# A change to a kernel

A Trainium2 kernel in Tile for eight cores. Each change is traced through the code before it is run; then its result is given, and at the end why.

## The inputs

From the reference program:

~~~python
kernel_name = 'mk_flamingo_gated_d1_seqx_r4_6d0349'
~~~

The reference program's inputs, by name, type and shape, before any split over the cores:

~~~text
x: bfloat16 [4, 512, 256]
ctx_1024: bfloat16 [4, 1024, 256]
g_xattn: bfloat16 [1]
g_ffn: bfloat16 [1]
L0_xattn_Wq: bfloat16 [256, 256]
L0_xattn_bq: bfloat16 [256]
L0_xattn_Wk: bfloat16 [256, 256]
L0_xattn_bk: bfloat16 [256]
L0_xattn_Wv: bfloat16 [256, 256]
L0_xattn_bv: bfloat16 [256]
L0_xattn_Wo: bfloat16 [256, 256]
L0_xattn_bo: bfloat16 [256]
L0_ffn_gate_w: bfloat16 [256, 8]
L0_ffn_gate_b: bfloat16 [8]
L0_ffn_sw1: bfloat16 [1, 256, 512]
L0_ffn_sb1: bfloat16 [1, 512]
L0_ffn_sw2: bfloat16 [1, 256, 256]
L0_ffn_sb2: bfloat16 [1, 256]
L0_ffn_rw1: bfloat16 [8, 256, 512]
L0_ffn_rb1: bfloat16 [8, 512]
L0_ffn_rw2: bfloat16 [8, 256, 256]
L0_ffn_rb2: bfloat16 [8, 256]
~~~

## The kernel

This version passes the check below.

~~~python
import numpy as np
import concourse.bass as bass
from concourse import mybir
from concourse.libnrt import (
    PhysicalAddress,
    get_dma_mask_from_physical,
    logical_to_physical_core_id,
)
BF = mybir.dt.bfloat16
FP = mybir.dt.float32
FR = mybir.dt.float32r
HF = mybir.dt.float16
AF = mybir.ActivationFunctionType
ALU = mybir.AluOpType
P = 128
NE = 9
def input_shard_spec():
    return {
        "x": (("core_a", "core_b"), "hbm", None),
        "ctx_1024": (("core_a", "core_b"), None, None),
    }
def kernel(tc, ins, outs):
    nc = tc.nc
    out = outs[0].rearrange("b s d -> (b s) d")
    with (
        tc.tile_pool(name="const", bufs=1) as cp,
        tc.tile_pool(name="work", bufs=2) as wp,
        tc.tile_pool(name="ptp", bufs=4) as ptp,
        tc.tile_pool(name="ps_o", bufs=1, space=bass.MemoryType.PSUM) as ps_o,
        tc.tile_pool(name="ps_w", bufs=3, space=bass.MemoryType.PSUM) as ps_w,
        tc.manual_schedule(),
    ):
        body(tc, nc, ins, out, cp, wp, ptp, ps_o, ps_w)
def body(tc, nc, ins, out, cp, wp, ptp, ps_o, ps_w):
    ps_s = None
    def bank(shape, dt=FP):
        return ps_w.tile(shape, dt, tag="w", name="w")
    def const(shape, dt, name):
        return cp.tile(shape, dt, name=name)
    row = lambda n: ins[n].rearrange("(a b) -> a b", a=1)
    half = lambda n: ins[n].rearrange("(c p) d -> p c d", p=P)
    x_sb = const([P, 2, 256], BF, "x_sb")
    wq = const([P, 2, 256], BF, "wq")
    wT = {n: const([P, 2, 256], BF, "wT_" + n) for n in ("Wk", "Wq", "Wv", "Wo")}
    ctxT = const([P, 2, 1024], BF, "ctxT")
    xs = ins["x"][0].rearrange("(h p) d -> p h d", p=P)
    ctx = ins["ctx_1024"][0]
    tload = nc.sync.dma_start_transpose
    nc.sync.dma_start(out=x_sb[:, 0, :], in_=xs[:, 0, :])
    nc.scalar.dma_start(out=wq[:], in_=half("L0_xattn_Wq"))
    tload(out=wT["Wk"][:], in_=ins["L0_xattn_Wk"][:, :])
    tload(out=ctxT[:, :, 0:256], in_=ctx[0:256, :])
    tload(out=wT["Wv"][:], in_=ins["L0_xattn_Wv"][:, :])
    tload(out=ctxT[:, :, 256:512], in_=ctx[256:512, :])
    tload(out=ctxT[:, :, 512:1024], in_=ctx[512:1024, :])
    nc.sync.dma_start(out=x_sb[:, 1, :], in_=xs[:, 1, :])
    tload(out=wT["Wo"][:], in_=ins["L0_xattn_Wo"][:, :])
    gts = const([P, 2], BF, "gts")
    nc.scalar.dma_start(out=gts[:, 0:1], in_=row("g_xattn").to_broadcast([P, 1]))
    nc.scalar.preload_act_table(AF.Exp)
    ident32 = const([P, P], FP, "ident32")
    ident = const([P, P], BF, "ident")
    identh = const([P, P], HF, "identh")
    hm8 = const([P, 8], FP, "hm8")
    hm = const([P, 4], FP, "hm")
    nc.gpsimd.memset(ident32[:], 1.0)
    nc.gpsimd.affine_select(out=ident32[:], in_=ident32[:], compare_op=ALU.is_equal, fill=0.0, base=0, pattern=[[-1, P]], channel_multiplier=1)
    idle = const([P, 512], BF, "idle")
    nc.vector.memset(idle[:], 0.0)
    brow = const([P, 4, 256], BF, "brow")
    nc.vector.memset(brow[:], 0.0)
    nc.gpsimd.dma_start(out=brow[0:1, 0, :], in_=row("L0_xattn_bq"))
    nc.gpsimd.dma_start(out=brow[0:1, 1, :], in_=row("L0_xattn_bv"))
    nc.gpsimd.memset(hm8[:], 1.0)
    nc.gpsimd.affine_select(out=hm8[:], in_=hm8[:], compare_op=ALU.is_ge, fill=0.0, base=0, pattern=[[-16, 8]], channel_multiplier=1)
    nc.gpsimd.affine_select(out=hm8[:], in_=hm8[:], compare_op=ALU.is_ge, fill=0.0, base=15, pattern=[[16, 8]], channel_multiplier=-1)
    mhalf = const([P, 1], FP, "mhalf")
    nc.vector.memset(mhalf[:], -0.5)
    ebase = const([P, 8], FP, "ebase")
    nc.vector.memset(ebase[:], float(np.e))
    nc.vector.tensor_copy(ident[:], ident32[:])
    nc.vector.tensor_copy(identh[:], ident32[:])
    V = const([P, 8, 16, 17], HF, "V")
    nc.vector.memset(V[:, :, :, 16:17], 1.0)
    b1_pad = const([P, 512], BF, "b1_pad")
    b2_pad = const([P, 256], BF, "b2_pad")
    nc.vector.memset(b1_pad[:], 0.0)
    nc.vector.memset(b2_pad[:], 0.0)
    one0 = lambda n: ident[:, 0:1].to_broadcast([P, n])
    one0h = lambda n: identh[:, 0:1].to_broadcast([P, n])
    b1r = const([P, NE, P], BF, "b1r")
    bot = const([P, 256], HF, "bot")
    cst = const([P, 256], FR, "cst")
    oneR = const([P, P], FR, "oneR")
    gatew = const([P, 2, 8], BF, "gatew")
    w1 = const([P, 2, NE, 512], BF, "w1")
    w2 = const([P, 2, NE, 256], BF, "w2")
    nc.sync.dma_start(out=brow[0:1, 2, :], in_=row("L0_xattn_bo"))
    nc.sync.dma_start(out=gts[:, 1:2], in_=row("g_ffn").to_broadcast([P, 1]))
    nc.sync.dma_start(out=brow[0:1, 3, 0:8], in_=row("L0_ffn_gate_b"))
    nc.sync.dma_start(out=gatew[:], in_=ins["L0_ffn_gate_w"].rearrange("(c p) e -> p c e", p=P))
    nc.sync.dma_start(out=b1_pad[0:8, :], in_=ins["L0_ffn_rb1"][:, :])
    nc.sync.dma_start(out=b1_pad[8:9, :], in_=ins["L0_ffn_sb1"][:, :])
    nc.sync.dma_start(out=b2_pad[0:8, :], in_=ins["L0_ffn_rb2"][:, :])
    nc.sync.dma_start(out=b2_pad[8:9, :], in_=ins["L0_ffn_sb2"][:, :])
    for c in range(2):
        nc.sync.dma_start(out=w1[:, c, 8, :], in_=ins["L0_ffn_sw1"][0][c * P:(c + 1) * P, :])
    for c in range(2):
        nc.sync.dma_start(out=w1[:, c, 0:8, :], in_=ins["L0_ffn_rw1"][:, c * P:(c + 1) * P, :].rearrange("e p f -> p e f"))
    for c in range(2):
        nc.sync.dma_start(out=w2[:, c, 8, :], in_=ins["L0_ffn_sw2"][0][c * P:(c + 1) * P, :])
        nc.sync.dma_start(out=w2[:, c, 0:8, :], in_=ins["L0_ffn_rw2"][:, c * P:(c + 1) * P, :].rearrange("e p f -> p e f"))
    def norm_a(src, safe=False):
        st = wp.tile([P, 6], FP, tag="st", name="st")
        mv = wp.tile([P, 2], FP, tag="mv", name="mv")
        ve = wp.tile([P, 1], FP, tag="ve", name="ve")
        rs = wp.tile([P, 1], FP, tag="rs", name="rs")
        nc.vector.bn_stats(st[:], src)
        nc.vector.bn_aggr(mv[:], st[:])
        nc.vector.tensor_scalar(ve[:], mv[:, 1:2], 1e-5, None, op0=ALU.add)
        if safe:
            nc.scalar.activation(rs[:], ve[:], AF.Sqrt)
            nc.vector.reciprocal(rs[:], rs[:])
        else:
            nc.gpsimd.tensor_tensor(rs[:], ve[:], mhalf[:], op=ALU.pow)
        return mv, rs
    def norm_b(src, dst, mr):
        nc.vector.tensor_scalar(dst, src, mr[0][:, 0:1], mr[1][:], op0=ALU.subtract, op1=ALU.mult)
    woR = wT["Wo"]
    KT = const([P, 2, 1024], HF, "KT")
    QX = const([P, 2, 4, P], HF, "QX")
    QX1 = const([P, 2, 8, P], HF, "QX1")
    xn = const([P, 2, 256], HF, "xn")
    xnT = const([P, 2, 2, P], HF, "xnT")
    def t_wq():
        pt = bank([P, 2, 256], BF)
        for o in range(2):
            for c in range(2):
                nc.tensor.transpose(pt[:, c, o * P:(o + 1) * P], wq[:, o, c * P:(c + 1) * P], ident[:])
        ac_copy(wT["Wq"][:], pt[:])
    Nx = {}
    def t_x(h):
        Nx[h] = norm_a(x_sb[:, h, :])
    def t_x1(h):
        norm_b(x_sb[:, h, :], xn[:, h, :], Nx[h])
    def t_x2(h):
        pt = bank([P, 2, P], HF)
        for c in range(2):
            nc.tensor.transpose(pt[:, c, :], xn[:, h, c * P:(c + 1) * P], identh[:])
        nc.vector.tensor_copy(xnT[:, h, :, :], pt[:])
    def proj_k(m, k0, k1, copy):
        n = (k1 - k0) * P
        pk = bank([P, n])
        for c in range(2):
            nc.tensor.matmul(pk[:], lhsT=wT["Wk"][:, c, m * P:(m + 1) * P], rhs=ctxT[:, c, k0 * P:k1 * P], start=c == 0, stop=c == 1)
        copy(KT[:, m, k0 * P:k1 * P], pk[:])
    Qp = {}
    def proj_q(m, hv, key=0):
        pq = Qp[m, hv, key] = bank([P, P])
        nc.tensor.matmul(pq[:], lhsT=brow[:, 0, m * P:(m + 1) * P], rhs=one0(P), start=True, stop=False)
        for c in range(2):
            nc.tensor.matmul(pq[:], lhsT=wT["Wq"][:, c, m * P:(m + 1) * P], rhs=xnT[:, hv, c, :], start=False, stop=c == 1)
    def expand_q(m, h0, h1, key=0):
        n = h1 - h0
        nc.vector.tensor_tensor(
            QX[:, m, h0:h1, :], Qp[m, 0, key][:].unsqueeze(1).to_broadcast([P, n, P]),
            hm[:, h0:h1].unsqueeze(2).to_broadcast([P, n, P]), op=ALU.mult)
    def expand_act(m, hs, key):
        for h in hs:
            nc.scalar.activation(QX[:, m, h, :], Qp[m, 0, key][:], AF.Copy, scale=hm[:, h:h + 1])
    def expand_q1(m):
        nc.vector.tensor_tensor(
            QX1[:, m, :, :], Qp[m, 1, 0][:].unsqueeze(1).to_broadcast([P, 8, P]),
            hm8[:].unsqueeze(2).to_broadcast([P, 8, P]), op=ALU.mult)
    def proj_v(kt):
        pv = bank([P, 256])
        for c in range(2):
            nc.tensor.matmul(pv[:], lhsT=ctxT[:, c, kt * P:(kt + 1) * P], rhs=wT["Wv"][:, c, :], start=c == 0, stop=c == 1)
        nc.vector.tensor_scalar(
            V[:, kt, :, 0:16], pv[:].rearrange("p (h d) -> p h d", d=16), tg[:, 0:1], None, op0=ALU.mult)
    def order(g):
        hv, r = divmod(g, 16)
        four, r = divmod(r, 8)
        m, i = divmod(r, 4)
        return hv, m, 4 * four + i
    Sb, Pb, Ob = {}, {}, {}
    def score(g):
        hv, m, kt = order(g)
        S = Sb[g] = ps_s.tile([P, 2, 4, P], FP, tag="S", name="S")
        for i in range(2):
            if 16 <= g <= 25:
                nc.tensor.matmul(S[:, i, :, :], lhsT=KT[:, m, kt * P:(kt + 1) * P], rhs=QX1[:, m, 4 * i:4 * i + 4, :], start=True, stop=True)
            else:
                r = slice(64 * i, 64 * i + 64)
                nc.tensor.matmul(S[:, i, :, :], lhsT=KT[r, m, kt * P:(kt + 1) * P], rhs=QX1[r, m, 4 * i:4 * i + 4, :] if hv else QX[r, m, :, :], start=True, stop=True, tile_position=(64 * i, 0))
    def expo(g):
        Pb[g] = ptp.tile([P, 8, P], BF, tag="pt", name="pt")
        nc.scalar.activation(Pb[g][:], Sb.pop(g)[:].rearrange("p a b q -> p (a b) q"), AF.Exp, scale=0.25)
    def pv(g):
        hv, m, kt = order(g)
        if g % 16 == 0:
            Ob[hv] = ps_o.tile([P, 16, 17], FP, tag="O", name="O")
        O, pt = Ob[hv], Pb.pop(g)
        for h in range(8):
            head = m * 8 + h
            nc.tensor.matmul(O[:, head, :], lhsT=pt[:, h, :], rhs=V[:, kt, head, :], start=g % 16 == 0 and h == 0, stop=kt == 7, skip_group_check=True)
    tg = const([P, 2], FP, "tg")
    D = [dict() for _ in range(2)]
    dv_copy = nc.vector.tensor_copy
    ac_copy = nc.scalar.copy
    b1c = const([P, 4, NE], FP, "b1c")
    bvB = const([P, 2, P], HF, "bvB")
    def bias_cols():
        pb = bank([P, 4, NE])
        for f in range(4):
            nc.tensor.matmul(pb[:, f, :], lhsT=b1_pad[:, f * P:(f + 1) * P], rhs=ident[:, 0:NE], start=True, stop=True)
        nc.vector.tensor_copy(b1c[:], pb[:])
        pv_ = bank([P, 2, P])
        for c in range(2):
            nc.tensor.matmul(pv_[:, c, :], lhsT=brow[:, 1, c * P:(c + 1) * P], rhs=one0(P), start=True, stop=True)
        nc.vector.tensor_scalar(bvB[:], pv_[:], tg[:, 0:1], None, op0=ALU.mult)
        nc.vector.tensor_scalar(bot[:], brow[:, 2, :], tg[:, 0:1], None, op0=ALU.mult)
    def out_bias():
        pc = bank([P, 256])
        nc.tensor.matmul(pc[:], lhsT=one0h(P), rhs=bot[:], start=True, stop=False)
        for c in range(2):
            nc.tensor.matmul(pc[:], lhsT=bvB[:, c, :], rhs=woR[:, c, :], start=False, stop=c == 1)
        nc.vector.tensor_copy(cst[:], pc[:])
        nc.vector.tensor_copy(oneR[:], ident32[:, 0:1].to_broadcast([P, P]))
    okt = const([P, 2, 16], BF, "okt")
    cnt = const([1, 1], mybir.dt.int32, "cnt")
    def check_a(hv):
        rc = D[hv]["rc"]
        lo = wp.tile([P, 16], BF, tag="lo", name="lo")
        hi = wp.tile([P, 16], BF, tag="hi", name="hi")
        nc.gpsimd.tensor_scalar(lo[:], rc[:], 1e-30, None, op0=ALU.is_ge)
        nc.gpsimd.tensor_scalar(hi[:], rc[:], 1e30, None, op0=ALU.is_le)
        nc.gpsimd.tensor_tensor(okt[:, hv, :], lo[:], hi[:], op=ALU.mult)
    def check_b():
        pk = bank([1, 32])
        nc.tensor.matmul(pk[:], lhsT=V[:, 0, 0, 16:17], rhs=okt[:].rearrange("p a h -> p (a h)"), start=True, stop=True)
        sm = wp.tile([1, 1], FP, tag="cn", name="cn")
        nc.vector.tensor_reduce(sm[:], pk[:], axis=mybir.AxisListType.X, op=ALU.add)
        nc.vector.tensor_copy(cnt[:], sm[:])
        nc.vector.tensor_scalar(pack[0:1, 512:513], sm[:], 4095.5, None, op0=ALU.is_lt)
    def out_a(hv):
        O = Ob[hv]
        rc = D[hv]["rc"] = wp.tile([P, 16], FP, tag="rc", name="rc")
        nc.vector.reciprocal(rc[:], O[:, :, 16])
        at = D[hv]["at"] = wp.tile([P, 16, 16], HF, tag="at", name="at")
        nc.vector.tensor_tensor(at[:], O[:, :, 0:16], rc[:].unsqueeze(2).to_broadcast([P, 16, 16]), op=ALU.mult)
    def out_b(hv, pa=None):
        pa = bank([P, 2, P], HF) if pa is None else pa
        for c in range(2):
            nc.tensor.transpose(pa[:, c, :], D[hv]["at"][:, 8 * c:8 * c + 8, :].rearrange("p h d -> p (h d)"), identh[:])
        aT = D[hv]["aT"] = wp.tile([P, 2, P], HF, tag="aT", name="aT")
        dv_copy(aT[:], pa[:])
    def out_c0(hv, po=None):
        po = D[hv]["po"] = bank([P, 256]) if po is None else po
        nc.tensor.matmul(po[:], lhsT=ident[:], rhs=x_sb[:, hv, :], start=True, stop=False)
        nc.tensor.matmul(po[:], lhsT=oneR[:], rhs=cst[:], start=False, stop=False)
    def out_c(hv):
        po = D[hv]["po"]
        for c in range(2):
            nc.tensor.matmul(po[:], lhsT=D[hv]["aT"][:, c, :], rhs=woR[:, c, :], start=False, stop=c == 1)
    def out_x(hv, copy):
        D[hv]["x1"] = wp.tile([P, 256], FP, tag="x1", name="x1")
        copy(D[hv]["x1"][:], D[hv]["po"][:])
    def out_n(hv, src="x1", safe=False):
        D[hv]["mr"] = norm_a(D[hv][src][:], safe)
    def out_c2(hv, src="x1"):
        xn2 = D[hv]["xn2"] = wp.tile([P, 256], FP, tag="xn2", name="xn2")
        norm_b(D[hv][src][:], xn2[:], D[hv]["mr"])
    def out_d(hv, names, copies, px=None):
        px = bank([P, 2, P]) if px is None else px
        for c in range(2):
            nc.tensor.transpose(px[:, c, :], D[hv]["xn2"][:, c * P:(c + 1) * P], ident32[:])
        for n, copy in zip(names, copies):
            D[hv][n] = wp.tile([P, 2, P], FR if n == "xR" else HF, tag=n, name=n)
            copy(D[hv][n][:], px[:])
    def gate_a(hv, safe=False, between=(), more=(), pre=None):
        xR = D[hv]["xR"]
        lg = bank([P, 8])
        nc.tensor.matmul(lg[:], lhsT=one0(P), rhs=brow[:, 3, 0:8], start=True, stop=False)
        for c in range(2):
            for f in between[2 * c:2 * c + 2]:
                f()
            nc.tensor.matmul(lg[:], lhsT=xR[:, c, :], rhs=gateR[:, c, :], start=False, stop=c == 1)
        if pre:
            pre()
        more = list(more)
        other = lambda: more.pop(0)() if more else None
        m8 = wp.tile([P, 8], FP, tag="m8", name="m8")
        nc.vector.max(m8[:], lg[:])
        other()
        ld = wp.tile([P, 8], FP, tag="ld", name="ld")
        nc.vector.tensor_scalar(ld[:], lg[:], m8[:, 0:1], None, op0=ALU.subtract)
        ex = wp.tile([P, 8], FP, tag="ex", name="ex")
        if safe:
            nc.scalar.activation(ex[:], ld[:], AF.Exp)
        elif hv:
            nc.scalar.activation(ex[:], ld[:], AF.Tanh, scale=0.5)
        else:
            nc.gpsimd.tensor_tensor(ex[:], ebase[:], ld[:], op=ALU.pow)
        mk = wp.tile([P, 8], FP, tag="mk", name="mk")
        ix = wp.tile([P, 8], mybir.dt.uint32, tag="ix", name="ix")
        nc.vector.max_index(ix[:], m8[:], lg[:])
        other()
        fx = wp.tile([P, 2], FP, tag="fx", name="fx")
        nc.vector.tensor_copy(fx[:], ix[:, 0:2])
        other()
        nc.vector.tensor_scalar(mk[:], iota8[:], fx[:, 0:1], None, op0=ALU.is_equal)
        other()
        nc.vector.scalar_tensor_tensor(mk[:], iota8[:], fx[:, 1:2], mk[:], op0=ALU.is_equal, op1=ALU.add)
        D[hv].update(ex=ex, mk=mk)
    def gate_b(hv, safe=False, more=()):
        ex, mk = D[hv]["ex"], D[hv]["mk"]
        more = list(more)
        other = lambda: more.pop(0)() if more else None
        if hv and not safe:
            de = wp.tile([P, 8], FP, tag="de", name="de")
            nc.vector.tensor_scalar(de[:], ex[:], -1.0, 1.0, op0=ALU.mult, op1=ALU.add)
            other()
            nc.vector.reciprocal(de[:], de[:])
            other()
            nc.vector.scalar_tensor_tensor(ex[:], ex[:], 1.0, de[:], op0=ALU.add, op1=ALU.mult)
            other()
        sm = wp.tile([P, 1], FP, tag="sm", name="sm")
        nc.vector.tensor_reduce(sm[:], ex[:], axis=mybir.AxisListType.X, op=ALU.add)
        other()
        rm = wp.tile([P, 1], FP, tag="rm", name="rm")
        nc.vector.reciprocal(rm[:], sm[:])
        other()
        cw = cws[hv]
        nc.vector.scalar_tensor_tensor(cw[:, 0:8], ex[:], rm[:], mk[:], op0=ALU.mult, op1=ALU.mult)
    def gate_c(hv, q):
        cw = cws[hv]
        if q == 0:
            D[hv]["cwB"] = wp.tile([P, 8, P], BF, tag="cwB", name="cwB")
        pb = bank([P, 4, P])
        for e in range(4):
            nc.tensor.matmul(pb[:, e, :], lhsT=cw[:, 4 * q + e:4 * q + e + 1].to_broadcast([P, P]), rhs=ident[:], start=True, stop=True)
        (ac_copy if hv else dv_copy)(D[hv]["cwB"][:, 4 * q:4 * q + 4, :], pb[:])
    def gate_d(hv):
        pw = bank([NE, P], BF)
        nc.tensor.transpose(pw[:], cws[hv][:], ident[:])
        nc.vector.tensor_copy(cwT[hv][0:NE, :], pw[:])
    cws = [const([P, NE], BF, "cw%d" % i) for i in range(2)]
    cwT = [const([P, P], BF, "cwT%d" % i) for i in range(2)]
    H = [const([P, NE, 2, P], BF, "H%d" % i) for i in range(2)]
    yo0 = const([P, 256], BF, "yo0")
    AB = {}
    def up_part(e, hv, lo, hi, bias):
        ab, x = AB[e, hv], D[hv]["xT"]
        if bias:
            nc.tensor.matmul(ab[:, lo:hi, :], lhsT=b1r[:, e, :], rhs=ident[:, lo:hi].unsqueeze(2).to_broadcast([P, hi - lo, P]), start=True, stop=False, skip_group_check=True)
        for f in range(lo, hi):
            for c in range(2):
                nc.tensor.matmul(ab[:, f, :], lhsT=w1[:, c, e, f * P:(f + 1) * P], rhs=x[:, c, :], start=not bias and c == 0, stop=c == 1, skip_group_check=True)
    def chunks(e, hv, ab):
        AB[e, hv] = ab
        return [lambda f=f: up_part(e, hv, f, f + 1, False) for f in range(4)]
    def up_a(e, hv, ab=None, bias=True):
        AB[e, hv] = bank([P, 4, P]) if ab is None else ab
        up_part(e, hv, 0, 2, bias)
    def up_b(e, hv, bias=False):
        up_part(e, hv, 2, 4, bias)
    def up(e, hv, ab=None):
        AB[e, hv] = bank([P, 4, P]) if ab is None else ab
        up_part(e, hv, 0, 4, True)
    def act_0(e, hv):
        sg = D[hv]["sg", e] = wp.tile([P, 2, P], BF, tag="sg", name="sg")
        th = wp.tile([P, 2, P], BF, tag="th", name="th")
        nc.scalar.activation(th[:], AB[e, hv][:, 0:2, :], AF.Tanh, scale=0.5)
        nc.gpsimd.tensor_scalar(sg[:], th[:], 0.5, 0.5, op0=ALU.mult, op1=ALU.add)
    def act_1(e, hv):
        if e < 8:
            sg = D[hv]["sg", e]
            cb = D[hv]["cwB"][:, e:e + 1, :].to_broadcast([P, 2, P])
            nc.vector.tensor_tensor(sg[:], sg[:], cb, op=ALU.mult)
    def act_2(e, hv):
        ss = D[hv]["ss", e] = wp.tile([P, 2, P], BF, tag="ss", name="ss")
        nc.vector.tensor_tensor(ss[:], AB[e, hv][:, 0:2, :], D[hv]["sg", e][:], op=ALU.mult)
    def act_3(e, hv):
        value(e, hv, D[hv]["ss", e], False)
    def value(e, hv, by, biased):
        ab = AB.pop((e, hv))
        if biased:
            nc.vector.tensor_tensor(H[hv][:, e], ab[:, 2:4, :], by[:], op=ALU.mult)
        else:
            for f in range(2):
                nc.vector.scalar_tensor_tensor(H[hv][:, e, f, :], ab[:, 2 + f, :], b1c[:, 2 + f, e:e + 1], by[:, f, :], op0=ALU.add, op1=ALU.mult)
    def act_s(e, hv, n=2):
        ab = AB[e, hv]
        sg = D[hv]["sg", e] = wp.tile([P, 2, P], BF, tag="sgs", name="sg", bufs=4)
        if n == 0:
            nc.scalar.activation(sg[:], ab[:, 0:2, :], AF.Silu)
        for f in range(n):
            nc.scalar.activation(sg[:, f, :], ab[:, f, :], AF.Silu, bias=b1c[:, f, e:e + 1])
    def act_v(e, hv):
        sb = D[hv]["sb", e] = wp.tile([P, 2, P], BF, tag="sbs", name="sb", bufs=4)
        ac_copy(sb[:], AB.pop((e, hv))[:, 2:4, :])
    def act_hv(e, hv):
        nc.vector.tensor_tensor(H[hv][:, e], D[hv]["sb", e][:], D[hv]["sg", e][:], op=ALU.mult)
    def act_h(e, hv, biased=True):
        value(e, hv, D[hv]["sg", e], biased)
    def act_w(e, hv, eng=None):
        cb = D[hv]["cwB"][:, e:e + 1, :].to_broadcast([P, 2, P])
        (eng or nc.vector).tensor_tensor(H[hv][:, e], H[hv][:, e], cb, op=ALU.mult)
    def down(hv, es, last=False):
        y = D[hv]["y"]
        for e in es:
            for f in range(2):
                nc.tensor.matmul(y[:], lhsT=H[hv][:, e, f, :], rhs=w2[:, f, e, :], start=False, stop=last and e == es[-1] and f == 1)
    def down_start(hv):
        y = D[hv]["y"] = ps_o.tile([P, 256], FP, tag="O", name="y") if hv == 0 else bank([P, 256])
        nc.tensor.matmul(y[:], lhsT=cwT[hv][:], rhs=b2_pad[:], start=True, stop=False)
    def finish(hv, dst=None):
        dst = pack[:, 256 * hv:256 * hv + 256] if dst is None else dst
        nc.vector.scalar_tensor_tensor(dst, D[hv]["y"][:], tg[:, 1:2], D[hv]["x1"][:], op0=ALU.mult, op1=ALU.add)
    ps_cm = tc.tile_pool(name="ps_s", bufs=2, space=bass.MemoryType.PSUM)
    ps_s = ps_cm.__enter__()
    junk = ps_o.tile([P, 512], FP, tag="O", name="junk")
    for _ in range(5):
        nc.tensor.matmul(junk[:], lhsT=idle[:, 0:P], rhs=idle[:], start=True, stop=True)
    def keep_warm(n, k=1, t=None):
        t = bank([P, n]) if t is None else t
        for _ in range(k):
            nc.tensor.matmul(t[:, 0:n], lhsT=idle[:, 0:P], rhs=idle[:, 0:n], start=True, stop=True)
    t_x(0)
    nc.gpsimd.tensor_tensor(hm[:], hm8[:, 0:4], hm8[:, 4:8], op=ALU.add)
    t_wq()
    for _ in range(2):
        nc.tensor.matmul(junk[:], lhsT=idle[:, 0:P], rhs=idle[:], start=True, stop=True)
    t_x1(0)
    t_x2(0)
    proj_k(0, 0, 2, ac_copy)
    proj_q(0, 0)
    proj_q(0, 0, 1)
    expand_q(0, 0, 3)
    expand_act(0, (3,), 1)
    nc.scalar.activation(tg[:, 0:1], gts[:, 0:1], AF.Tanh)
    score(0)
    score(1)
    proj_k(0, 2, 4, dv_copy)
    proj_q(1, 0)
    proj_k(1, 0, 2, dv_copy)
    expand_q(1, 0, 4)
    gateR = const([P, 2, 8], FR, "gateR")
    iota8 = const([P, 8], FP, "iota8")
    for i in range(8):
        nc.gpsimd.memset(iota8[:, i:i + 1], float(i))
    nc.gpsimd.memset(b1r[:], 0.0)
    nc.sync.dma_start(out=b1r[0:4, 0:8, :], in_=ins["L0_ffn_rb1"].rearrange("e (f p) -> f e p", p=P))
    nc.sync.dma_start(out=b1r[0:4, 8, :], in_=ins["L0_ffn_sb1"][0].rearrange("(f p) -> f p", p=P))
    recv = [const([P, 8, 256], BF, "recv0"), const([P, 8, 514], BF, "recv1")]
    pack = const([P, 514], BF, "pack")
    nc.gpsimd.memset(recv[0][:], 0.0)
    nc.gpsimd.memset(pack[:, 512:514], 0.0)
    for hv in range(2):
        nc.gpsimd.memset(cwT[hv][:], 0.0)
        nc.gpsimd.memset(cws[hv][:, 8:9], 1.0)
    fill = {g: [] for g in range(33)}
    add = lambda g, f, *a, **k: fill[g].append(lambda: f(*a, **k))
    add(0, proj_v, 0)
    add(1, proj_v, 1)
    add(2, proj_k, 1, 2, 4, dv_copy)
    add(2, proj_v, 2)
    add(2, t_x, 1)
    add(4, nc.gpsimd.memset, recv[1][:], 0.0)
    add(3, proj_v, 3)
    add(4, proj_k, 0, 4, 6, dv_copy)
    add(4, t_x1, 1)
    add(5, proj_v, 4)
    add(6, proj_k, 0, 6, 8, dv_copy)
    add(6, t_x2, 1)
    add(7, proj_v, 5)
    add(8, proj_k, 1, 4, 6, dv_copy)
    add(9, proj_v, 6)
    add(10, proj_k, 1, 6, 8, dv_copy)
    add(11, proj_v, 7)
    add(11, proj_q, 0, 1)
    add(11, expand_q1, 0)
    add(12, proj_q, 1, 1)
    add(13, expand_q1, 1)
    add(11, lambda: nc.scalar.activation(tg[:, 1:2], gts[:, 1:2], AF.Tanh))
    add(14, bias_cols)
    add(15, out_bias)
    add(14, dv_copy, gateR[:], gatew[:])
    for g in range(12, 15):
        add(g, keep_warm, 256)
    add(16, out_a, 0)
    add(16, check_a, 0)
    add(17, out_c0, 0)
    add(17, out_b, 0)
    add(18, out_c, 0)
    add(18, out_x, 0, dv_copy)
    add(18, out_n, 0)
    add(20, out_c2, 0)
    add(21, out_d, 0, ("xR", "xT"), (dv_copy, dv_copy))
    add(22, gate_a, 0)
    add(23, up_a, 8, 0)
    add(24, up_b, 8, 0)
    add(24, gate_b, 0)
    add(25, act_0, 8, 0)
    add(25, up_a, 0, 0)
    add(25, up_b, 0, 0)
    add(25, act_2, 8, 0)
    add(25, act_3, 8, 0)
    add(25, gate_c, 0, 0)
    add(27, act_0, 0, 0)
    add(27, up_a, 1, 0, None, False)
    add(27, up_b, 1, 0, True)
    for f in (act_1, act_2, act_3):
        add(27, f, 0, 0)
    add(29, gate_c, 0, 1)
    add(29, gate_d, 0)
    late = {g: [] for g in range(32)}
    for g in range(31):
        late[g + 2 if g < 10 else 18 if g == 16 else g + 1].append(g)
    pair0 = 25
    for g in range(32):
        expo(g)
        if g < pair0:
            if g + 2 < min(32, pair0 + 1):
                score(g + 2)
            for k in late[g]:
                pv(k)
            for f in fill[g]:
                f()
        elif g % 2 and g < 31:
            score(g + 1)
            score(g + 2)
            for k in late[g] + [g]:
                pv(k)
            for f in fill[g - 1] * (g > pair0) + fill[g]:
                f()
    nc.scalar.preload_act_table(AF.Silu)
    ps_cm.__exit__(None, None, None)
    with tc.tile_pool(name="ps_t", bufs=4, space=bass.MemoryType.PSUM, reuse_waits="tile") as ps_t:
        def up_0(e):
            up_a(e, 0, ps_t.tile([P, 4, P], FP, tag="t", name="t"), False)
            up_b(e, 0, True)
        def up_1(e, ab=None):
            up_a(e, 1, ps_t.tile([P, 4, P], FP, tag="t", name="t") if ab is None else ab, False)
            up_b(e, 1)
            act_s(e, 1)
        def act_sv(e):
            act_s(e, 0)
            act_v(e, 0)
        def act_hw(e, eng=None):
            act_hv(e, 0)
            act_w(e, 0, eng)
        pv(30)
        up_0(2)
        pv(31)
        out_a(1)
        up_0(3)
        out_b(1, ps_t.tile([P, 2, P], HF, tag="t", name="pa"))
        act_sv(1)
        act_sv(2)
        out_c0(1, ps_t.tile([P, 256], FP, tag="t", name="po"))
        up_a(4, 0, bank([P, 4, P]), False)
        out_c(1)
        out_n(1, "po")
        up_b(4, 0, True)
        check_a(1)
        act_sv(3)
        out_x(1, ac_copy)
        act_sv(4)
        up_0(5)
        act_hw(1)
        act_hw(2, nc.gpsimd)
        out_c2(1, "po")
        up_0(6)
        act_sv(5)
        down_start(0)
        down(0, [8, 0])
        out_d(1, ("xT", "xR"), (dv_copy, ac_copy))
        down(0, [1])
        up_0(7)
        def pre():
            act_sv(6)
            act_s(0, 1)
        gate_a(1, between=chunks(0, 1, ps_t.tile([P, 4, P], FP, tag="t", name="t")), pre=pre,
               more=[lambda: act_hv(3, 0), lambda: act_hv(4, 0), lambda: act_w(3, 0), lambda: act_w(4, 0)])
        gate_b(1, more=[lambda: act_hv(5, 0), lambda: act_w(5, 0, nc.gpsimd), lambda: act_hv(6, 0), lambda: act_w(6, 0)])
        up_1(1)
        act_sv(7)
        up_1(2, bank([P, 4, P]))
        up_1(3, bank([P, 4, P]))
        act_h(0, 1, False)
        act_h(1, 1, False)
        up_a(4, 1, ps_t.tile([P, 4, P], FP, tag="t", name="t"), False)
        up_b(4, 1)
        gate_c(1, 0)
        act_s(4, 1)
        act_h(2, 1, False)
        down(0, [2, 3, 4])
        gate_c(1, 1)
        act_hw(7)
        act_h(3, 1, False)
        act_w(0, 1, nc.gpsimd)
        gate_d(1)
        act_w(1, 1)
        act_h(4, 1, False)
        down(0, [5, 6, 7], True)
        finish(0, yo0[:])
        up_1(5)
        act_w(2, 1, nc.gpsimd)
        check_b()
        up_1(6)
        act_h(5, 1, False)
        act_w(3, 1)
        down_start(1)
        up_1(7)
        act_w(4, 1, nc.gpsimd)
        act_h(6, 1, False)
        down(1, [0, 1, 2])
        act_w(5, 1)
        up_1(8)
        act_h(7, 1, False)
        act_w(6, 1, nc.gpsimd)
        act_w(7, 1)
        act_h(8, 1, False)
        down(1, [3, 4, 5, 7, 6, 8], True)
        ac_copy(pack[:, 0:256], yo0[:])
        inside = nc.values_load(cnt[0:1, 0:1], engines=[mybir.EngineType.PE, mybir.EngineType.Activation, mybir.EngineType.DVE], min_val=0, max_val=4096)
        finish(1)
        def again(hv):
            O = Ob[hv] = ps_o.tile([P, 16, 17], FP, tag="O", name="O")
            for head in range(16):
                m, b, h = head // 8, head // 4 % 2, head % 4
                r = slice(0, P) if hv else slice(64 * b, 64 * b + 64)
                q = QX1[:, m, head % 8, :] if hv else QX[r, m, h, :]
                mx = wp.tile([P, 2], FP, tag="mx", name="mx")
                S = []
                for i in range(2):
                    S.append(ps_t.tile([P, 512], FP, tag="t", name="S"))
                    nc.tensor.matmul(S[i][:], lhsT=q, rhs=KT[r, m, i * 512:(i + 1) * 512], start=True, stop=True, tile_position=(0 if hv else 64 * b, 0))
                    nc.vector.tensor_reduce(mx[:, i:i + 1], S[i][:], axis=mybir.AxisListType.X, op=ALU.max)
                nm = wp.tile([P, 1], FP, tag="nm", name="nm")
                nc.vector.tensor_scalar(nm[:], mx[:, 0:1], mx[:, 1:2], -0.25, op0=ALU.max, op1=ALU.mult)
                pq = wp.tile([P, 8, P], BF, tag="pq", name="pq")
                for i in range(2):
                    nc.scalar.activation(pq[:, 4 * i:4 * i + 4, :].rearrange("p k n -> p (k n)"), S[i][:], AF.Exp, bias=nm[:], scale=0.25)
                pp = bank([P, 8, P], BF)
                for k in range(8):
                    nc.tensor.transpose(pp[:, k, :], pq[:, k, :], ident[:])
                pT = wp.tile([P, 8, P], BF, tag="pT", name="pT")
                nc.vector.tensor_copy(pT[:], pp[:])
                for k in range(8):
                    nc.tensor.matmul(O[:, head, :], lhsT=pT[:, k, :], rhs=V[:, k, head, :], start=head == 0 and k == 0, stop=k == 7, skip_group_check=True)
            out_a(hv)
            out_b(hv)
            out_c0(hv)
            out_c(hv)
            out_x(hv, dv_copy)
            out_n(hv, safe=True)
            out_c2(hv)
            out_d(hv, ("xR", "xT"), (dv_copy, dv_copy))
            gate_a(hv, True)
            gate_b(hv, True)
            gate_c(hv, 0)
            gate_c(hv, 1)
            gate_d(hv)
            y = D[hv]["y"] = ps_o.tile([P, 256], FP, tag="O", name="y")
            nc.tensor.matmul(y[:], lhsT=cwT[hv][:], rhs=b2_pad[:], start=True, stop=False)
            for e in (8, 0, 1, 2, 3, 4, 5, 6, 7):
                up(e, hv)
                act_s(e, hv, 0)
                act_h(e, hv)
                if e < 8:
                    act_w(e, hv)
                down(hv, [e], e == 7)
            finish(hv)
        with tc.If(inside < 4096, preferred_fallthrough_block=False):
            for hv in range(2):
                again(hv)
    groups = [list(range(8))]
    with tc.collective(replica_groups=groups, shared_outs=[recv[0][:], recv[1][:]], sems=2) as cc:
        for arm in tc.SwitchCoreId([mybir.EngineType.Pool]):
            rank = arm.logical % 8
            base = arm.logical - rank
            root = logical_to_physical_core_id(base, arm.node_id_4)
            pa = PhysicalAddress.from_phys(root, node_id=arm.node_id_4)
            if not rank:
                cc.wait_entry_barrier(synchronizes=[recv[0][:], recv[1][:]])
            for i, src in enumerate((yo0, pack)):
                if rank:
                    cc.remote_dma(
                        recv[i][:, rank, :], src[:],
                        remote_sem=cc.sems[i], pid=pa.pnc, routing_id=pa.rid,
                        dma_engine_mask=get_dma_mask_from_physical(int(arm) % 128, root))
                else:
                    total = sum(
                        bin(get_dma_mask_from_physical(logical_to_physical_core_id(base + r, arm.node_id_4), root)).count("1")
                        for r in range(1, 8))
                    cc.wait_inc(cc.sems[i], total, acquire=[recv[i][:]])
    ov = out.rearrange("(r h p) d -> h p r d", r=8, h=2)
    nc.sync.dma_start(out=ov[0][:, 1:8, :], in_=recv[0][:, 1:8, :])
    for hv in range(2):
        nc.scalar.dma_start(out=ov[hv][:, 0, :], in_=pack[:, 256 * hv:256 * hv + 256])
    nc.sync.dma_start(out=ov[1][:, 1:8, :], in_=recv[1][:, 1:8, 256:512])
    redo = const([1, 1], mybir.dt.int32, "redo")
    rsum = const([1, 1], FP, "rsum")
    nc.vector.tensor_reduce(rsum[:], recv[1][0:1, 1:8, 512], axis=mybir.AxisListType.X, op=ALU.add)
    nc.vector.tensor_copy(redo[:], rsum[:])
    again0 = nc.values_load(redo[0:1, 0:1], engines=[mybir.EngineType.SP], min_val=0, max_val=7)
    with tc.If(again0 > 0):
        nc.sync.dma_start(out=ov[0][:, 1:8, :], in_=recv[1][:, 1:8, 0:256])
~~~

## The check

Each version is built for the chip and then run in the instruction-level simulator with its race detector on. The run must end, and the outputs must be finite and agree with the reference within bounds. A version can fail by a data race, a semaphore race, a deadlock, NaN or inf, wrong values, a read of memory that it has not written, or a refusal by the build. The simulator fills memory that was never written with NaN and refuses most reads of bytes that still belong to an earlier tile. Tile gives a tile its slot at its first write; tiles of one tag take their slots in the order in which the code first writes them, while other ready work may be reordered; a deadlock over slots is found when the kernel is built. The race detector takes semaphore waits and drains, with what follows from them, as order. Queue order serves between TensorE's matmuls and transposes, except in the row-tile case below; on another engine it does not order a compute instruction's write after an earlier compute instruction's read, whatever the distance. It also counts as data races, when nothing orders them, two engines on one PSUM bank and 32-partition quadrant, reads included; two matmuls from different row tiles of one tiling mode into one bank and quadrant; and two Pool instructions in which different Q7 cores both read or both write the same 16 partitions, the cores being counted from each operand's start partition. A wait on an engine's compute instruction covers its earlier compute instructions. Most reads of SBUF or PSUM bytes last written under another tensor's name are refused, padding included.

## Change 1, to the kernel above

~~~diff
--- before.py
+++ after.py
@@ -307,11 +307,16 @@
         nc.vector.max_index(ix[:], m8[:], lg[:])
         other()
         fx = wp.tile([P, 2], FP, tag="fx", name="fx")
-        nc.vector.tensor_copy(fx[:], ix[:, 0:2])
-        other()
-        nc.vector.tensor_scalar(mk[:], iota8[:], fx[:, 0:1], None, op0=ALU.is_equal)
-        other()
-        nc.vector.scalar_tensor_tensor(mk[:], iota8[:], fx[:, 1:2], mk[:], op0=ALU.is_equal, op1=ALU.add)
+        if hv and not safe:
+            mj = wp.tile([P, 8], FP, tag="mj", name="mj")
+            nc.gpsimd.tensor_copy(fx[:], ix[:, 0:2])
+            nc.gpsimd.tensor_scalar(mk[:], iota8[:], fx[:, 0:1], None, op0=ALU.is_equal)
+            nc.gpsimd.tensor_scalar(mj[:], iota8[:], fx[:, 1:2], None, op0=ALU.is_equal)
+            nc.gpsimd.tensor_tensor(mk[:], mk[:], mj[:], op=ALU.add)
+        else:
+            nc.vector.tensor_copy(fx[:], ix[:, 0:2])
+            nc.vector.tensor_scalar(mk[:], iota8[:], fx[:, 0:1], None, op0=ALU.is_equal)
+            nc.vector.scalar_tensor_tensor(mk[:], iota8[:], fx[:, 1:2], mk[:], op0=ALU.is_equal, op1=ALU.add)
         D[hv].update(ex=ex, mk=mk)
     def gate_b(hv, safe=False, more=()):
         ex, mk = D[hv]["ex"], D[hv]["mk"]
@@ -359,7 +364,7 @@
                 nc.tensor.matmul(ab[:, f, :], lhsT=w1[:, c, e, f * P:(f + 1) * P], rhs=x[:, c, :], start=not bias and c == 0, stop=c == 1, skip_group_check=True)
     def chunks(e, hv, ab):
         AB[e, hv] = ab
-        return [lambda f=f: up_part(e, hv, f, f + 1, False) for f in range(4)]
+        return [lambda: up_part(e, hv, 0, 1, False), lambda: up_part(e, hv, 1, 2, False), lambda: up_part(e, hv, 2, 4, True)]
     def up_a(e, hv, ab=None, bias=True):
         AB[e, hv] = bank([P, 4, P]) if ab is None else ab
         up_part(e, hv, 0, 2, bias)
@@ -541,9 +546,9 @@
         def up_0(e):
             up_a(e, 0, ps_t.tile([P, 4, P], FP, tag="t", name="t"), False)
             up_b(e, 0, True)
-        def up_1(e, ab=None):
+        def up_1(e, ab=None, biased=False):
             up_a(e, 1, ps_t.tile([P, 4, P], FP, tag="t", name="t") if ab is None else ab, False)
-            up_b(e, 1)
+            up_b(e, 1, biased)
             act_s(e, 1)
         def act_sv(e):
             act_s(e, 0)
@@ -583,27 +588,27 @@
             act_sv(6)
             act_s(0, 1)
         gate_a(1, between=chunks(0, 1, ps_t.tile([P, 4, P], FP, tag="t", name="t")), pre=pre,
-               more=[lambda: act_hv(3, 0), lambda: act_hv(4, 0), lambda: act_w(3, 0), lambda: act_w(4, 0)])
-        gate_b(1, more=[lambda: act_hv(5, 0), lambda: act_w(5, 0, nc.gpsimd), lambda: act_hv(6, 0), lambda: act_w(6, 0)])
-        up_1(1)
+               more=[lambda: act_hv(3, 0), lambda: act_hv(4, 0), lambda: act_hv(5, 0)])
+        for e in (3, 4, 5):
+            act_w(e, 0, nc.gpsimd)
+        gate_b(1, more=[lambda: act_h(0, 1), lambda: act_hv(6, 0), lambda: act_w(6, 0)])
+        up_1(1, None, True)
         act_sv(7)
-        up_1(2, bank([P, 4, P]))
-        up_1(3, bank([P, 4, P]))
-        act_h(0, 1, False)
-        act_h(1, 1, False)
-        up_a(4, 1, ps_t.tile([P, 4, P], FP, tag="t", name="t"), False)
-        up_b(4, 1)
+        up_1(2, bank([P, 4, P]), True)
+        act_h(1, 1)
+        up_1(3, bank([P, 4, P]), True)
+        act_h(2, 1)
+        up_1(4, None, True)
         gate_c(1, 0)
-        act_s(4, 1)
-        act_h(2, 1, False)
+        act_h(3, 1)
+        act_hv(7, 0)
+        act_w(7, 0, nc.gpsimd)
         down(0, [2, 3, 4])
         gate_c(1, 1)
-        act_hw(7)
-        act_h(3, 1, False)
+        act_h(4, 1)
+        gate_d(1)
         act_w(0, 1, nc.gpsimd)
-        gate_d(1)
         act_w(1, 1)
-        act_h(4, 1, False)
         down(0, [5, 6, 7], True)
         finish(0, yo0[:])
         up_1(5)
~~~

### Trace

1. The diff in order.
   - `gate_a` tail: for `hv and not safe`, `fx`, `mk` and a new work tile `mj` are produced on GpSimd. Otherwise they stay on VectorE. Two `other()` calls, formerly after the `fx` copy and after the first `mk` write, are gone from both branches.
   - `chunks`: four closures become three, and the last is `up_part(e, hv, 2, 4, True)` on a `ps_t` bank.
   - `up_1`: gains `biased=False`, passed to `up_b`.
   - Tail of the main sequence: `more` lists for `gate_a(1)` and `gate_b(1)` change, a loop `act_w(e, 0, nc.gpsimd)` for e = 3, 4, 5 is added, `up_1` and `act_h` calls become biased, and calls are reordered. Touched: `H[0]`, `H[1]`, tags `sgs`, `sbs`, `w`, `t`.

2. GpSimd operands. `fx`, `ix`, `iota8`, `mk` and `mj` are all work or const tiles in SBUF. The Trainium skill (PSUM page) says GpSimd cannot touch PSUM, and none of these is there; `lg` is still read only by VectorE. Every operand starts at partition 0, so each Q7 core keeps its own 16 partitions. `mj` is [128, 8] FP, 32 bytes per partition with two buffers, which is small. `mj` is written by `tensor_scalar` before `tensor_tensor` reads it. The arithmetic is unchanged: (iota = fx0) + (iota = fx1). This closes.

3. Does the biased third chunk break the bank holding chunks 0 and 1? f = 0 and f = 1 each run c = 0 with start and c = 1 with stop. Then the bias matmul starts on columns `2:4`, and this clears the written bits of the whole bank, not its data. Groups 0 and 1 are already complete and nothing accumulates onto them again. The bias matmul sets the bits of columns 2 and 3, and the later matmuls with `start=False` add there. Product: `b1r[k, 0, p] * ident[k, f]` summed over k gives row f of the bias, for f = 2 and 3. `b1r` rows 0 to 3 come from the two loads, the others from the memset. The values are correct.

4. Does the slicing of `between` still reach all chunks? c = 0 takes items 0 and 1; c = 1 takes `[2:4]`, which is item 2 alone. All three run, in a bank other than that of `lg`.

5. Is the bias added once? Chunk 0 and `up_1(1..4)` are biased, and their `act_h(e, 1)` calls use the default `biased=True`, so `value` multiplies `ab[:, 2:4, :]` directly. Experts 5 to 8 keep `up_1(e)` unbiased with `act_h(e, 1, False)`, which adds `b1c`. `act_s` adds `b1c` for f = 0 and 1 in both cases. Consistent.

6. Slot order of `sgs`, four buffers. First writes run: 1, 2, 3, 4, 5, 6 for half 0, then (0,1), (1,1), 7 for half 0, (2,1), (3,1), (4,1), (5,1). The tile (0,1) has a slot at the latest once that of 3 is freed by `act_hv(3, 0)` after `max`; (1,1) at the latest once that of 4 is freed too. `max` needs only `lg`, whose matmuls precede `pre`, so no cycle forms. (2,1) and (3,1) take the slots of (0,1) and 6, both read in `gate_b`; (4,1) follows `act_h(1, 1)`; (5,1) has a slot at the latest once 7 is read by `act_hv(7, 0)`.

7. PSUM tags. `t` order stays 5, 6, 7, (0,1), (1,1), (4,1); (1,1) follows 5, drained by `act_v`, and (4,1) follows 6. `w` order: `lg`, (2,1), (3,1), two `gate_c` banks, then `pw`. The second `gate_c` bank follows (2,1), drained by `act_h(2, 1)` printed earlier; `pw` follows (3,1), drained by `act_h(3, 1)`, also earlier. No cycle.

8. How many entries of `more` does the new `gate_a(1)` consume? The list is `act_hv(3, 0)`, `act_hv(4, 0)`, `act_hv(5, 0)`. `other` is `more.pop(0)() if more else None`. Remaining calls in the function: one after `nc.vector.max(m8[:], lg[:])` and one after `nc.vector.max_index(...)`. Between `max` and `max_index`, the `ld` and `ex` lines contain none. The new `if` branch contains none, nor does the `else`. The old function had four calls for four entries; the new one has two for three. So the first call runs expert 3, the second runs expert 4, and `act_hv(5, 0)` stays in a local list that is dropped on return.

9. Does another line perform expert 5's product? `gate_b(1, more=[...])` now holds `act_h(0, 1)`, `act_hv(6, 0)` and `act_w(6, 0)`. Its five `other()` sites (after `de`, its reciprocal, `ex`, `sm`, `rm`) consume all three. The former `act_hv(5, 0)` there is removed. After it only `act_hv(7, 0)` appears for half 0. The `act_h(5, 1, False)` line writes `H[1]`, a different tile. `again` writes `H[0]` only later and conditionally. So nothing writes `H[0][:, 5]` beforehand.

10. First read of `H[0][:, 5]`. The added loop reaches e = 5 and executes `tensor_tensor(H[hv][:, e], H[hv][:, e], cb, op=ALU.mult)` on GpSimd with input `H[0][:, 5]`. `H0` is a const tile with one buffer, no memset covers it, and slices 8, 0, 1, 2, 3, 4 only have been written. The 256 BF elements per partition of slice 5 are read unwritten. The same slice then feeds `down(0, [5, 6, 7], True)`, `finish(0, yo0[:])` and the output.

11. Does the lost call instead block a slot? Expert 5's `sg` and `sb` tiles are written by `act_s` and `act_v` and never read; a release depends on accessors, and those writes finish. So no hang precedes the read.

12. Weighing: the arithmetic, the bank flags, the slot cycles and the engine rules close. The uninitialised read in step 10 is fixed by the trace of Python calls and occurs on every schedule. The simulator's NaN fill means it could also be reported as NaN at that product, but the origin is a read of never-written bytes. The forecast is a failure by that read, with NaN as the second possibility.

Verdict before the run: it reads memory that it has not written, or goes out of bounds (chance of passing: 2 in 100).

### Result

The version read memory that it had not written, or went out of bounds.

~~~text
concourse.bass_interp.WorkerFailure: Worker process crashed during simulation: 1 (exit code 1), 2 (exit code 1), 3 (exit code 1), 4 (exit code 1), 5 (exit code 1), 6 (exit code 1), 7 (exit code 1), 8 (exit code 1)
Worker 1 raised RuntimeError: Attempt to read data for sbuf tensor H0_195 (id: 47) accessed memory that's uninitialized
(The other workers' errors are in this exception's `raised`, and on stderr.)
~~~

## Trying a fix

Steps 8 to 10 found it: worker 1 names H0_195, the const tile H0, whose slice 5 `act_w(5, 0, nc.gpsimd)` reads after two `other()` calls dropped `act_hv(5, 0)`. That product must precede the loop; calling it directly there keeps both shortened branches.

~~~diff
--- before.py
+++ after.py
@@ -589,5 +589,6 @@
             act_s(0, 1)
         gate_a(1, between=chunks(0, 1, ps_t.tile([P, 4, P], FP, tag="t", name="t")), pre=pre,
-               more=[lambda: act_hv(3, 0), lambda: act_hv(4, 0), lambda: act_hv(5, 0)])
+               more=[lambda: act_hv(3, 0), lambda: act_hv(4, 0)])
+        act_hv(5, 0)
         for e in (3, 4, 5):
             act_w(e, 0, nc.gpsimd)
~~~

Slice 5 is now written on VectorE before GpSimd multiplies it, and `gate_a(1)` has two entries for two calls. `gate_b(1)` has five calls for three entries. The call adds no tile; it releases expert 5's `sgs` buffer before `act_sv(7)` needs it. The biased banks and the orders of `t` and `w` close on recount. A fault hidden behind the early crash is the remaining risk, and it is small. Chance of passing: 89 in 100.

The patched version passed the check.

The pass confirms that computing expert 5's product before the loop suffices; the patched version was not run on a chip. The patch cures the fault. It keeps the change's other edits, and the product now stands in program order after the mask operations, which `gate_a(1)` issues on GpSimd. In the cause, "two `other()` calls dropped" is loose: the two that remain leave the third entry unpopped. `gate_a` and `gate_b` still drop surplus entries silently; draining `more` in them would mend that.

## Why change 1 failed

A deferred call runs only if an `other()` pops it before the helper returns. Before the change, four calls met four entries in `gate_a(1)`, and `act_hv(5, 0)` was the first entry of `gate_b(1)`, ahead of its `act_w`.

A chip would be harmed too (not run): whatever bytes lay in slice 5 would be scaled, fed to `down(0, [5, 6, 7], True)` and reach `yo0` as expert 5's share.

The trace in hindsight. The forecast was right. Step 8 decided it by counting, step 9 excluded another writer, and step 10 found the first reader; these steps hold. The recount agrees: four old calls for four entries, five sites in `gate_b` for its three, four buffers for `sgs` and for `t`, three for `w`, and 256 elements in slice 5.

The result settles the doubt left in step 12 between an unwritten read and NaN: the read itself was refused. It also shows that no refusal or slot deadlock at build came first. The pass of the patched version, with the other edits kept, agrees with the closings of steps 2 to 7 in the simulator.

To carry over. When a change edits a helper that interleaves queued callbacks, count its pop sites on the path taken against the entries every caller passes, and look for a drain before return; then find the first reader of what a dropped callback would have written.
